# A change to a kernel

A Trainium2 kernel in raw Bass. Each change is traced through the code before it is run; then its result is given, and at the end why.

## The kernel

This version passes the check below. Parts that the changes do not touch are left out, as marked.

~~~python
from contextlib import ExitStack
import numpy as np
import concourse.bass as bass
from concourse import mybir
ALU = mybir.AluOpType
ACT = mybir.ActivationFunctionType
F32 = mybir.dt.float32
I32 = mybir.dt.int32
AX_X = mybir.AxisListType.X
P = 128
B = 2
H = W = 64
L = H * W
N = B * L
TILE = 128
TILES = N // TILE
TPG = 4
GROUPS = TILES // TPG
GPB = GROUPS // B
SPAN = TPG * TILE
O = 256
HALVES = O // P
BRANCHES = [("b4", 7), ("b3", 3), ("b1", 1), ("b2", 1)]
TAPS_OF = [k * k for _, k in BRANCHES]
TAPS = sum(TAPS_OF)
# ... lines 26 to 34 left out
    def __init__(self, eng, sem, base=0):
        self.eng, self.sem, self.base, self.n = eng, sem, base, 0
# ... lines 37 to 49 left out
    def sb(name, shape, dt=F32):
        return ctx.enter_context(nc.sbuf_tensor(f"{tag}_{name}", shape, dt))
    def pb(name, shape, dt=F32):
        return ctx.enter_context(nc.psum_tensor(f"{tag}_{name}", shape, dt))
    def sem(name):
        held.append(nc.alloc_semaphore(f"{tag}_{name}"))
        return held[-1]
# ... lines 57 to 59 left out
        _, _, sem = tools(nc, ctx, "id")
# ... lines 61 to 69 left out
def layer_norm(nc, tag, ident, x_dram, tok_sb, eps, chan_at=None):
    with ExitStack() as ctx:
        sb, pb, sem = tools(nc, ctx, tag)
# ... lines 73 to 82 left out
        loaded = [sem(f"loaded{s}") for s in range(2)]
# ... lines 84 to 96 left out
        def _(sp):
            for s in range(2):
                sp.dma_start(x_in[s][:], x_dram[0, :, s * SPAN:(s + 1) * SPAN]).then_inc(loaded[s], 16)
            for b in range(B):
                with sp.Fori(0, GPB // 2 - (1 if b == 0 else 0)) as i:
                    for s in range(2):
# ... lines 103 to 105 left out
                        sp.dma_start(x_in[s][:], x_dram[b, :, bass.ds(gl * SPAN, SPAN)]).then_inc(loaded[s], 16)
# ... lines 107 to 231 left out
def image_norm(nc, ident, d, table, t):
    x_dram, eps = d["x"], 1e-6
    with ExitStack() as ctx:
        sb, pb, sem = tools(nc, ctx, "ln0")
# ... lines 236 to 247 left out
        x_loaded = [sem(f"x_loaded{s}") for s in range(2)]
# ... lines 249 to 277 left out
        def _(pe):
            pe.sem_inc(back, 2)
            def turn(g, s):
                pe.wait_ge(x_loaded[s], (g + 2 - s) * 8)
# ... lines 282 to 341 left out
        def _(act):
            def load(b, gl, s):
                at = slice(gl * SPAN, (gl + 1) * SPAN) if isinstance(gl, int) else bass.ds(gl * SPAN, SPAN)
                nc.scalar.dma_start(x_in[s][:], x_dram[b, :, at]).then_inc(x_loaded[s], 16)
# ... lines 346 to 374 left out
def deformable(nc, ident, table, t, xp_dram, tap_w, y_dram, stats_sb, mean_sb):
# ... lines 376 to 391 left out
    with ExitStack() as ctx:
        sb, pb, sem = tools(nc, ctx, "df")
# ... lines 394 to 422 left out
        loaded = t.loaded
# ... lines 424 to 445 left out
        summed = sem("summed")
# ... lines 447 to 452 left out
        stored = [sem(f"stored{br}") for br in range(len(BRANCHES))]
# ... lines 454 to 456 left out
        def group_loop(eng, unit, after=lambda g, ring, tap: None):
# ... lines 458 to 472 left out
        def _(sp):
# ... lines 474 to 477 left out
            def load_tap(g, tap, pair):
                sp.wait_ge(multiplied, g * TAPS + tap + 3)
                at = slice(tap, tap + 1) if isinstance(tap, int) else bass.ds(tap, 1)
                sp.dma_start(tapw[pair][:].unsqueeze(1), tap_w[:, at, :]).then_inc(tap_loaded[pair], 16)
            def store(b, gl, br):
                at = slice(gl * SPAN, (gl + 1) * SPAN) if isinstance(gl, int) else bass.ds(gl * SPAN, SPAN)
                sp.wait_ge(acc_free, (b * GPB + gl) * len(BRANCHES) + br + 4)
                for h in range(HALVES):
                    sp.dma_start(y_dram[br][b, h, :, at], y_sb[br][:, h, :]).then_inc(stored[br], 16)
            def settle(b, gl, br):
                sp.wait_ge(stored[br], (b * GPB + gl + 1) * (16 * HALVES))
# ... lines 489 to 528 left out
        def _(pool):
            def unit(g, ring, use, tap, slot, pair):
                n = g * TAPS + tap
                pool.wait_ge(summed, n + 1)
# ... lines 533 to 541 left out
        def _(dve):
# ... lines 543 to 548 left out
            def unit(g, ring, use, tap, slot, pair):
# ... lines 550 to 566 left out
                dve.wait_ge(summed, n + SLOTS)
# ... lines 568 to 572 left out
                nc.vector.tensor_tensor(left, left, part_ps[:, :, 0, :], ALU.add).then_inc(paired, 1)
                nc.vector.tensor_tensor(part_ps[:, :, 1, :], corners[slot][:, :, 1, :], part_ps[:, :, 1, :],
                                        ALU.add).then_inc(paired, 1)
                dve.wait_ge(turned, n + 1)
                dve.wait_ge(paired, 2 * (n + 1))
                nc.vector.tensor_tensor(sampled[pair][:], left, part_ps[:, :, 1, :], ALU.add).then_inc(summed, 1)
# ... lines 579 to 611 left out
            def indices(c, ring):
# ... lines 613 to 625 left out
                v.tensor_tensor(index_sb[:, bass.ds(ring, 1)].rearrange("p o k j -> p (o j) k"),
                                rowi[:], first_of, ALU.add).then_inc(index_ready, 1)
# ... lines 628 to 675 left out
            for b in range(B):
                nc.vector.tensor_reduce(total[:, b:b + 1], t.xpad[:, b, HALO:HALO + H, HALO:HALO + W],
                                        mybir.AxisListType.XY, ALU.add).then_inc(reduced, 1)
            dve.wait_ge(reduced, B)
            nc.vector.tensor_scalar(mean_sb[:], total[:], 1.0 / L, None, ALU.mult).then_inc(averaged, 1)
# ... lines 681 to 691 left out
            dve.sem_inc(summed, SLOTS)
# ... lines 693 to 697 left out
        def _(pe):
# ... lines 699 to 726 left out
            def turn(g, tap, pair):
                n = g * TAPS + tap
                pe.wait_ge(operand, n + 1)
                pe.wait_ge(summed, n + SLOTS + 1)
# ... lines 731 to 751 left out
            for g in range(GROUPS):
                for tap in range(TAPS):
                    turn(g, tap, tap % 2)
                    for half, c in ((0, g + 2), (1, g + 1), (1, g + 2)):
# ... lines 756 to 758 left out
                        at = tap - TAPS if half == 1 and c == g + 2 else tap
# ... lines 760 to 768 left out
        def _(act):
# ... lines 770 to 797 left out
            def weigh(g, use, tap, slot):
                act.wait_ge(dealt, g * TAPS + tap + 1)
                act.wait_ge(gathered[slot], (use + 1) * (16 * TPG))
                for v in range(4):
                    if v == 2:
                        act.wait_ge(summed, g * TAPS + tap + SLOTS)
# ... lines 804 to 859 left out
def group_moments(nc, tag, average, mean, var, gamma, beta, scale, shift, cols, eps):
    with ExitStack() as ctx:
        sb, pb, sem = tools(nc, ctx, tag)
# ... lines 863 to 876 left out
        def _(pe):
            nc.tensor.matmul(ps[0][:, 0:cols], average[:], mean[:], start=True, stop=True).then_inc(averaged, 1)
            nc.tensor.matmul(ps[1][:, 0:cols], average[:], var[:], start=True, stop=True).then_inc(averaged, 1)
            pe.wait_ge(squared, 1)
            nc.tensor.matmul(ps[2][:, 0:cols], average[:], apart[:], start=True, stop=True).then_inc(averaged, 1)
# ... lines 882 to 886 left out
        def _(dve):
# ... lines 888 to 898 left out
            nc.vector.tensor_tensor(gvar[:], gvar[:], ps[2][:, 0:cols], ALU.add).then_inc(spread, 1)
# ... lines 900 to 909 left out
def mix_tokens(nc, d, ident, fused, scale_f, shift_f, x_dram, out_dram, norm_sb):
    E = EXPERTS
    RING = 6
    with ExitStack() as ctx:
        sb, pb, sem = tools(nc, ctx, "mx")
# ... lines 915 to 941 left out
        at = sb("at", [P, TPG, 2])
# ... lines 943 to 950 left out
        out_ps = pb("out_ps", [P, SPAN])
        expert_ps = [pb(f"expert_ps{s}", [P, E, P]) for s in range(2)]
        loaded = sem("loaded")
        cleared = sem("cleared")
        placed = sem("placed")
        x_loaded = [sem(f"x_loaded{r}") for r in range(RING)]
        active = sem("active")
# ... lines 958 to 973 left out
        gated = sem("gated")
# ... lines 975 to 980 left out
        mixed = sem("mixed")
        stored = [sem(f"stored{r}") for r in range(RING)]
        steps = sem("steps")
        block = ctx.enter_context(nc.Block())
        def cols(g):
            return slice(g * SPAN, (g + 1) * SPAN)
# ... lines 987 to 993 left out
        def _(sp):
            def load(g):
                r = g % RING
                if g >= RING:
                    sp.wait_ge(stored[r], 16 * (g // RING))
                    sp.wait_ge(turned2, g - RING + 1)
                sp.dma_start(x[r][:], pixels(x_dram, g)).then_inc(x_loaded[r], 16)
# ... lines 1001 to 1004 left out
            sp.dma_start(router_b[:], d["router_b"].broadcast_to([P, E])).then_inc(loaded, 16)
# ... lines 1006 to 1010 left out
            for g in range(GROUPS):
                sp.wait_ge(mixed, g + 1)
                sp.dma_start(pixels(out_dram, g), x[g % RING][:]).then_inc(stored[g % RING], 16)
                if g + RING - 1 < GROUPS:
                    load(g + RING - 1)
            for r in range(RING):
                sp.wait_ge(stored[r], 16 * len(range(r, GROUPS, RING)))
        @block.gpsimd
        def _(pool):
            for g in range(GROUPS):
                pool.wait_ge(x_loaded[g % RING], 16 * (g // RING + 1))
                pool.wait_ge(active, g + 1)
                nc.gpsimd.tensor_tensor(x[g % RING][:], x[g % RING][:], fused[:, cols(g)], ALU.add).then_inc(x_ready, 1)
        @block.tensor
        def _(pe):
# ... lines 1026 to 1047 left out
            def turn_mixed(g):
                pe.wait_ge(mixed, g + 1)
# ... lines 1050 to 1078 left out
            def turn_gate(g):
                pe.wait_ge(gated, g + 1)
                nc.tensor.transpose(small_ps[0:TPG * E, P:2 * P], gate[g % 2][:].rearrange("p j e -> p (j e)"),
                                    ident[:]).then_inc(gate_turned, 1)
            def add_bias(g):
                pe.wait_ge(gate_kept, g + 1)
                if g >= 1:
                    pe.wait_ge(mixed, g)
# ... lines 1087 to 1126 left out
        def _(act):
            act.wait_ge(cleared, 3)
            def activate(g):
                f = fused[:, cols(g)]
                nc.scalar.activation(f, f, ACT.Relu, bias=shift_f[:, g // GPB:g // GPB + 1],
                                     scale=scale_f[:, g // GPB:g // GPB + 1]).then_inc(active, 1)
# ... lines 1133 to 1142 left out
            def keep_norm(g):
                act.wait_ge(back2, g + 1)
                nc.scalar.activation(norm_sb[:, cols(g)], chan_ps[:], ACT.Copy).then_inc(norm_kept, 1)
# ... lines 1146 to 1173 left out
        def _(dve):
# ... lines 1175 to 1182 left out
            def weigh(g, j):
                t = g * TPG + j
                dve.wait_ge(gated, g + 1)
# ... lines 1186 to 1231 left out
            def shift(g):
                dve.wait_ge(routed, g + 1)
                own.done(v.tensor_tensor(logit[:], small_ps[:, 0:TPG * E].rearrange("p (j e) -> p j e", e=E),
                                         router_b[:].unsqueeze(1).broadcast_to([P, TPG, E]), ALU.add))
# ... lines 1236 to 1241 left out
            def rank(g):
                dve.wait_ge(exped, g + 1)
                own.done(v.tensor_reduce(total[:], ez[:], AX_X, ALU.add))
# ... lines 1245 to 1254 left out
                own.done(v.tensor_reduce(peak[:], top[:, :, 0:2], AX_X, ALU.add))
                own.settle()
                own.done(v.tensor_copy(at[:], top_at[:, :, 0:2]))
                own.done(v.reciprocal(peak[:], peak[:]))
                own.settle()
            def choose_two(g):
                mine = gate[g % 2]
                own.done(v.tensor_tensor(share[:], top[:, :, 0:2],
                                         peak[:].unsqueeze(2).broadcast_to([P, TPG, 2]), ALU.mult))
                numbers = number[:].unsqueeze(1).broadcast_to([P, TPG, E])
# ... lines 1265 to 1267 left out
                own.done(v.tensor_tensor(mine[:], numbers, every(at[:, :, 0]), ALU.is_equal))
                own.done(v.tensor_tensor(pick[:], numbers, every(at[:, :, 1]), ALU.is_equal))
# ... lines 1270 to 1273 left out
                v.tensor_tensor(mine[:], mine[:], pick[:], ALU.add).then_inc(gated, 1)
            def finish(g):
                dve.wait_ge(accumulated, TPG * (g + 1))
                v.tensor_tensor(x[g % RING][:], x[g % RING][:], out_ps[:], ALU.add).then_inc(mixed, 1)
# ... lines 1278 to 1302 left out
def fuse(nc, d, ident, y_dram, stats_sb, mean_sb, x_dram, out_dram, norm_sb):
    with ExitStack() as ctx:
        sb, pb, sem = tools(nc, ctx, "fu")
# ... lines 1306 to 1328 left out
        with ExitStack() as c2:
# ... lines 1330 to 1332 left out
            loaded = sem2("loaded")
# ... lines 1334 to 1350 left out
            def _(dve):
                own = Tally(dve, steps)
                own.done(nc.vector.memset(var[:], 0.0))
                cols = [(b, br, h) for b in range(B) for br in range(len(BRANCHES)) for h in range(HALVES)]
                for n, (b, br, h) in enumerate(cols):
                    own.done(nc.vector.bn_aggr(mvs[:, n, :], stats_sb[:, br, h, (1 + b * GPB) * 6:(1 + (b + 1) * GPB) * 6]))
                own.settle()
                for n, (b, br, h) in enumerate(cols):
# ... lines 1359 to 1369 left out
        with ExitStack() as c2:
# ... lines 1371 to 1378 left out
            active = sem2("active")
# ... lines 1380 to 1397 left out
            def _(act):
# ... lines 1399 to 1407 left out
                for b in range(B):
                    with act.Fori(0, GPB // 2) as i:
                        for s in range(2):
# ... lines 1411 to 1413 left out
                            for t in range(TERMS):
                                c = column(b, t // HALVES, t % HALVES)
                                nc.scalar.activation(y_in[s][t][:], y_in[s][t][:], ACT.Relu,
                                                     bias=shift[:, c:c + 1], scale=scale[:, c:c + 1])\
                                    .then_inc(active, 1)
# ... lines 1419 to 1422 left out
            def _(pe):
# ... lines 1424 to 1428 left out
                with pe.Fori(0, GROUPS // 2) as i:
                    for s in range(2):
                        g = 2 * i + s
                        pe.wait_ge(fused_done, g + 1)
                        for t in range(TERMS):
                            pe.wait_ge(active, g * TERMS + t + 1)
# ... lines 1435 to 1452 left out
        mix_tokens(nc, d, ident, fused, scale_f, shift_f, x_dram, out_dram, norm_sb)
class SampleTiles:
    def __init__(self, nc, ctx):
        sb, _, sem = tools(nc, ctx, "st")
# ... lines 1457 to 1463 left out
        self.loaded = sem("loaded")
# ... lines 1465 to 1475 left out
ZX = 2 * DI // P
# ... lines 1477 to 1485 left out
def project_and_filter(nc, d, ident, norm_sb, u_dram, total_sb, peak_sb, ztotal_sb, zpeak_sb):
# ... lines 1487 to 1493 left out
    RING = 8
# ... lines 1495 to 1498 left out
    with ExitStack() as ctx:
        sb, pb, sem = tools(nc, ctx, "dw")
# ... lines 1501 to 1511 left out
        loaded = sem("loaded")
# ... lines 1513 to 1521 left out
        stored = [sem(f"stored{s}") for s in range(4)]
# ... lines 1523 to 1538 left out
        def _(sp):
            sp.dma_start(in_w[:], d["in_w"]).then_inc(loaded, 16)
            sp.dma_start(dw_w[:], d["dw_w"]).then_inc(loaded, 16)
            for m in range(CHUNKS):
                blk, b, c = item(m)
                sp.wait_ge(filtered, m + 1)
                sp.dma_start(u_dram[blk, b, :, c * SPAN:(c + 1) * SPAN], u[m % 4][:]).then_inc(stored[m % 4], 16)
            for s in range(4):
                sp.wait_ge(stored[s], 16 * (CHUNKS // 4))
        @block.gpsimd
        def _(pool):
            for s in range(2):
                nc.gpsimd.memset(padded[s][:], 0.0).then_inc(cleared, 1)
            for m in range(CHUNKS):
# ... lines 1553 to 1555 left out
                for k in range(1, POOL_TAPS):
                    i = m * POOL_TAPS + k
                    pool.wait_ge(scaled_done, i + 1)
                    if k == 1:
                        nc.gpsimd.tensor_tensor(into, scaled[(i - 1) % RING][:], scaled[i % RING][:],
                                                ALU.add).then_inc(consumed, 2)
                    else:
                        pool.wait_ge(consumed, i)
                        nc.gpsimd.tensor_tensor(into, into, scaled[i % RING][:], ALU.add).then_inc(consumed, 1)
        @block.tensor
        def _(pe):
            pe.wait_ge(loaded, 32)
            pe.wait_ge(cleared, 2)
            def project(m):
# ... lines 1570 to 1572 left out
                nc.tensor.matmul(proj_ps[m % 2][:], in_w[:, blk * P:(blk + 1) * P],
                                 norm_sb[:, b * L + c * SPAN:b * L + (c + 1) * SPAN], start=True, stop=True)\
# ... lines 1575 to 1607 left out
        def _(act):
# ... lines 1609 to 1632 left out
            def add_up(m):
# ... lines 1634 to 1642 left out
                for j in range(TPG):
                    at = b * (TILES // B) + c * TPG + j
                    ins = nc.scalar.activation(junk[m % 2][:, j * P:(j + 1) * P], turn_ps[m % 2][:, j, :], ACT.Copy,
                                               accum_out=ztotal_sb[:, blk - ZX // 2, at:at + 1])
# ... lines 1647 to 1661 left out
        def _(dve):
# ... lines 1663 to 1665 left out
            def peak_z(m):
                blk, b, c = item(m)
                at = b * (TILES // B) + c * TPG
                dve.wait_ge(totalled, m + 1)
                v.tensor_reduce(zpeak_sb[:, blk - ZX // 2, at:at + TPG], turn_ps[m % 2][:], AX_X,
                                ALU.max).then_inc(peaked, 1)
            for first in range(0, CHUNKS, 2):
                both = (first, first + 1)
                for k, tap in enumerate(v_taps[:-1]):
                    for m in both:
# ... lines 1676 to 1681 left out
                        own.done(v.scalar_tensor_tensor(out=into, in0=rows_at(m, *tap), scalar=weight(m, tap),
                                                        in1=into, op0=ALU.mult, op1=ALU.add))
# ... lines 1684 to 1686 left out
                for m in both:
                    dve.wait_ge(steps, own.n - 1 if m == first else own.n - 1)
                    dve.wait_ge(consumed, (m + 1) * POOL_TAPS)
                    own.done(v.tensor_tensor(conv_ps[m % 4][:], conv_ps[m % 4][:], aside[m % 4][:], ALU.add))
                for m in both:
                    dve.wait_ge(steps, own.n - 1 if m == first else own.n)
                    dve.sem_inc(joined, 1)
                    if m >= 4:
                        dve.wait_ge(stored[m % 4], 16 * (m // 4))
                        dve.wait_ge(totalled, m - 3)
                    v.scalar_tensor_tensor(out=image(u[m % 4]), in0=rows_at(m, *v_taps[-1]),
                                           scalar=weight(m, v_taps[-1]), in1=image(conv_ps[m % 4]),
                                           op0=ALU.mult, op1=ALU.add).then_inc(filtered, 1)
# ... lines 1700 to 1708 left out
def attention(nc, d, ident, total_sb, peak_sb, ztotal_sb, zpeak_sb, conv1_sb, zs_dram, gate_dram):
    RED = DI // 16
    with ExitStack() as ctx:
        sb, pb, sem = tools(nc, ctx, "at")
# ... lines 1713 to 1728 left out
        loaded = sem("loaded")
# ... lines 1730 to 1740 left out
        summed = sem("summed")
# ... lines 1742 to 1745 left out
        def _(sp):
# ... lines 1747 to 1752 left out
            sp.dma_start(sides[:, half + L:], zeros[:]).then_inc(written, 16)
            sp.wait_ge(rows_done, 2)
            for k in range(2):
                for b in range(B):
                    t0 = b * (TILES // B)
                    sp.dma_start(zs_dram[k, b, half:half + L].rearrange("(t p) -> t p", p=P),
                                 rows[t0:t0 + TILES // B, k, :]).then_inc(written, 16)
            sp.wait_ge(written, 16 * (2 + 2 * B))
            for k in range(2):
                for b in range(B):
                    t0 = b * (TILES // B)
                    at = zs_dram[k, b]
                    src = bass.AP(tensor=at.tensor, offset=at.offset, ap=[[P, TILES // B], [1, P + SPATIAL - 1]])
                    sp.dma_start(window[t0:t0 + TILES // B, k, :], src).then_inc(windowed, 16)
            sp.wait_ge(gate_done, 1)
            sp.dma_start(gate_dram.rearrange("b (t p) -> (b t) p", p=P), gate[:]).then_inc(written, 16)
# ... lines 1769 to 1786 left out
        def _(act):
# ... lines 1788 to 1791 left out
            nc.scalar.activation(hidden[:].rearrange("p k b -> p (k b)"), ps[0][0:RED, 0:2 * B],
                                 ACT.Silu).then_inc(hidden_done, 1)
# ... lines 1794 to 1796 left out
            act.wait_ge(summed, 2 * SPATIAL)
            nc.scalar.activation(gate[:], acc[:], ACT.Sigmoid).then_inc(gate_done, 1)
        @block.vector
        def _(dve):
# ... lines 1801 to 1803 left out
            own.done(v.tensor_tensor(zmean[:], ztotal_sb[:, 0, :], ztotal_sb[:, 1, :], ALU.add))
# ... lines 1805 to 1807 left out
            for h in range(HALVES):
                own.done(v.tensor_reduce(pooled[:, h, 0, :], total_sb[:, h], AX_X, ALU.add))
                own.done(v.tensor_reduce(pooled[:, h, 1, :], peak_sb[:, h], AX_X, ALU.max))
            own.settle()
            v.tensor_scalar(pooled[:, :, 0, :], pooled[:, :, 0, :], 1.0 / L, None, ALU.mult).then_inc(pool_done, 1)
            dve.wait_ge(hidden_done, 1)
            v.tensor_tensor(both[:], hidden[:, 0, :], hidden[:, 1, :], ALU.add).then_inc(both_done, 1)
# ... lines 1815 to 1821 left out
            for n in range(2 * SPATIAL):
                k, tap = n // SPATIAL, n % SPATIAL
                src = window[:, k, tap:tap + P]
                if n == 0:
                    v.tensor_scalar(acc[:], src, spatial_w[:, 0:1], None, ALU.mult).then_inc(summed, 1)
                else:
                    dve.wait_ge(summed, n)
                    v.scalar_tensor_tensor(out=acc[:], in0=src, scalar=spatial_w[:, n:n + 1], in1=acc[:],
                                           op0=ALU.mult, op1=ALU.add).then_inc(summed, 1)
            own.settle()
def causal(nc, tag, d, b, u_dram, conv1_sb, xs_sb):
    with ExitStack() as ctx:
        sb, _, sem = tools(nc, ctx, tag)
        u = [sb(f"u{h}", [P, CONV1 - 1 + L]) for h in range(HALVES)]
        bias = sb("bias", [P, HALVES])
        loaded = [sem(f"loaded{h}") for h in range(HALVES)]
        cleared = sem("cleared")
        steps = sem("steps")
        summed = sem("summed")
        active = sem("active")
        PARTS = 4
        LP = L // PARTS
        block = ctx.enter_context(nc.Block())
        @block.sync
        def _(sp):
            for h in range(HALVES):
                sp.dma_start(u[h][:, CONV1 - 1:], u_dram[h, b]).then_inc(loaded[h], 16)
            sp.dma_start(bias[:], d["conv1_b"]).then_inc(loaded[0], 16)
        @block.vector
        def _(dve):
# ... lines 1852 to 1855 left out
            for h in range(HALVES):
                dve.wait_ge(loaded[h], 32 if h == 0 else 16)
                for k in range(CONV1):
                    for q in range(PARTS):
# ... lines 1860 to 1864 left out
                        else:
                            dve.wait_ge(steps, n - PARTS + 1)
                            ins = nc.vector.scalar_tensor_tensor(out=dst, in0=src, scalar=w, in1=dst,
                                                                 op0=ALU.mult, op1=ALU.add)
# ... lines 1869 to 1871 left out
        def _(act):
            act.wait_ge(loaded[0], 32)
            for h in range(HALVES):
                for q in range(PARTS):
                    act.wait_ge(steps, h * CONV1 * PARTS + (CONV1 - 1) * PARTS + q + 1)
                    part = xs_sb[:, h, q * LP:(q + 1) * LP]
                    nc.scalar.activation(part, part, ACT.Silu, bias=bias[:, h:h + 1]).then_inc(active, 1)
def step_sizes(nc, tag, d, b, ident, xs_sb, delta_sb, dut_sb, bt_sb, c_dram):
# ... lines 1880 to 1882 left out
    with ExitStack() as ctx:
        sb, pb, sem = tools(nc, ctx, tag)
# ... lines 1885 to 1899 left out
        loaded = sem("loaded")
# ... lines 1901 to 1903 left out
        stored = [sem(f"stored{s}") for s in range(2)]
# ... lines 1905 to 1915 left out
        def cols(c):
            return slice(c * SPAN, (c + 1) * SPAN)
        @block.sync
        def _(sp):
# ... lines 1920 to 1922 left out
            for c in range(GPB):
                sp.wait_ge(kept, c + 1)
                sp.dma_start(c_dram[b, :, cols(c)], low[c % 2][STATES:BC, :]).then_inc(stored[c % 2], 16)
            for s in range(2):
                sp.wait_ge(stored[s], 16 * (GPB // 2))
        @block.tensor
        def _(pe):
            pe.wait_ge(loaded, 16 * 3)
            def project(c):
                if c >= 1:
                    pe.wait_ge(kept, c)
                for h in range(HALVES):
                    m = nc.tensor.matmul(low_ps[0:BC + DT_RANK, :], xproj[:, h, :], xs_sb[:, h, cols(c)],
# ... lines 1936 to 1944 left out
            def turn(c):
# ... lines 1946 to 1949 left out
                for q in range(2):
                    if c >= 1:
                        pe.wait_ge(turn_kept, 2 * (c - 1) + q + 1)
                    for j in range(2):
                        at = (2 * q + j) * TILE
                        for h in range(HALVES):
                            t = nc.tensor.transpose(dut_ps[q][:, j, h * P:(h + 1) * P], du[c % 2][:, h, at:at + TILE],
# ... lines 1957 to 1968 left out
        def _(act):
            act.wait_ge(loaded, 16 * 3)
            act.wait_ge(one_set, 1)
            def keep_low(c):
                act.wait_ge(lowered, c + 1)
                if c >= 2:
                    act.wait_ge(spread, HALVES * (c - 1))
                    act.wait_ge(turned, 2 * (c - 1))
                    act.wait_ge(stored[c % 2], 16 * (c // 2))
# ... lines 1978 to 1994 left out
            def keep_turned(c):
                for q in range(2):
                    act.wait_ge(turned, 2 * c + q + 1)
                    at = c * TPG + 2 * q
                    nc.scalar.activation(dut_sb[:, at:at + 2, :], dut_ps[q][:], ACT.Copy).then_inc(turn_kept, 1)
# ... lines 2000 to 2012 left out
        def _(dve):
# ... lines 2014 to 2017 left out
            for c in range(GPB):
                s = c % 2
                for h in both:
                    dve.wait_ge(exped, HALVES * c + h + 1)
                    own.done(v.tensor_scalar(poly[h][:], e_sb[s][h][:], SERIES[0], SERIES[1], ALU.mult, ALU.add))
                for term in (0.0, *SERIES[2:]):
                    for h in both:
                        dve.wait_ge(steps, own.n - 1)
                        own.done(v.scalar_tensor_tensor(out=poly[h][:], in0=poly[h][:], scalar=term,
                                                        in1=e_sb[s][h][:], op0=ALU.add, op1=ALU.mult))
# ... lines 2028 to 2034 left out
                for h in both:
                    dve.wait_ge(steps, own.n - 1 + h)
                    v.scalar_tensor_tensor(out=delta_sb[:, h, cols(c)], in0=v_sb[s][h][:], scalar=0.0,
                                           in1=poly[h][:], op0=ALU.max, op1=ALU.add).then_inc(stepped, 1)
                if c >= 2:
                    dve.wait_ge(turned, 2 * (c - 1))
                for h in both:
                    dve.wait_ge(stepped, HALVES * c + h + 1)
                    v.tensor_tensor(du[s][:, h, :], delta_sb[:, h, cols(c)], xs_sb[:, h, cols(c)],
# ... lines 2044 to 2048 left out
def scan(nc, tag, d, b, ident, delta_sb, dut_sb, bt_sb, c_dram):
    CHUNKS = L // CHUNK
    LANES = STATES * HALVES
    RING = 4
    with ExitStack() as ctx:
        sb, pb, sem = tools(nc, ctx, tag)
# ... lines 2055 to 2065 left out
        loaded = sem("loaded")
# ... lines 2067 to 2087 left out
        def _(sp):
            sp.dma_start(a_log[:], d["a_log"]).then_inc(loaded, 16)
            def fetch(ch, n, s):
# ... lines 2091 to 2093 left out
                sp.dma_start(c_row[s][:], row.broadcast_to([P, CHUNK])).then_inc(c_loaded[s], 16)
# ... lines 2095 to 2130 left out
        def _(dve):
# ... lines 2132 to 2143 left out
            def advance(ch, n, s):
                k = ch * STATES + n
                for h in range(HALVES):
# ... lines 2147 to 2151 left out
                    v.tensor_tensor_scan(out=state[2 * s + h][:], data0=decay[2 * s + h][:], data1=drive_ps[h][:],
                                         initial=carry[:, bass.ds(n, 1), h], op0=ALU.mult,
                                         op1=ALU.add).then_inc(scanned, 1)
# ... lines 2155 to 2176 left out
                for j in range(TPC):
                    t = nc.tensor.transpose(drive_ps[h][:, j * TILE:(j + 1) * TILE],
                                            product[s][:, j, h * P:(h + 1) * P], ident[:])
                t.then_inc(turned, 1)
            def gather(ch, n, s, h):
                u = (ch * STATES + n) * HALVES + h
                first = isinstance(n, int) and n == 0
                last = isinstance(n, int) and n == STATES - 1
                pe.wait_ge(read_done, u + 1 + RING)
                if first and ch > 0:
                    pe.wait_ge(y_kept, (ch - 1) * HALVES + h + 1)
                for j in sorted(range(TPC), key=lambda j: last and j % 4 == 0):
                    opens, closes = first and j % 4 == 0, last and j % 4 == 0
                    m = nc.tensor.matmul(y_ps[h][:, j, :], read[2 * s + h][:, j * TILE:(j + 1) * TILE], ident[:],
                                         start=opens, stop=closes, is_transpose=True,
                                         skip_group_check=not (opens or closes))
                m.then_inc(added, 1)
            def step(ch, n, s):
                k = ch * STATES + n
                ends = isinstance(n, int) and n == STATES - 1 and ch == CHUNKS - 1
                if not ends:
                    turn(k + 1, 1 - s, 0)
                if not isinstance(n, int) or n > 0:
                    gather(ch, n - 1, 1 - s, 1)
                elif ch > 0:
                    gather(ch - 1, STATES - 1, 1, 1)
                if not ends:
                    turn(k + 1, 1 - s, 1)
                gather(ch, n, s, 0)
            for h in range(HALVES):
                turn(0, 0, h)
            for ch in range(CHUNKS):
                states(pe, ch, step)
            gather(CHUNKS - 1, STATES - 1, 1, 1)
def gate_and_project(nc, tag, d, b, ident, xs_sb, yt_sb, u_dram, gate_dram, x_dram, out_dram):
    with ExitStack() as ctx:
# ... lines 2213 to 2227 stand in the diff
        skipped = sem("skipped")
# ... lines 2229 to 2270 stand in the diff
                dve.wait_ge(turned, c + 1)
                if c >= 2:
                    dve.wait_ge(product, c - 1)
                for h in range(HALVES):
                    v.scalar_tensor_tensor(out=gated[s][:, h, :], in0=xs_sb[:, h, cols(c)], scalar=skip[:, h:h + 1],
# ... lines 2276 to 2286 stand in the diff
                if c + 1 < GPB:
                    weigh(c + 1)
                mix(c)
                if c >= 1:
                    finish(c - 1)
            finish(GPB - 1)
# ... lines 2293 to 2301 stand in the diff
            def turn(c):
                if c >= 2:
                    pe.wait_ge(skipped, HALVES * (c - 1))
                for h in range(HALVES):
                    for j in range(TPG):
                        t = nc.tensor.transpose(y_ps[c % 2][:, h, j * TILE:(j + 1) * TILE],
                                                yt_sb[:, c * TPG + j, h * P:(h + 1) * P], ident[:])
                t.then_inc(turned, 1)
            def project(c):
                s = c % 2
                pe.wait_ge(mixed, c + 1)
                if c >= 2:
                    pe.wait_ge(summed, c - 1)
                for h in range(HALVES):
                    m = nc.tensor.matmul(out_ps[s][:], out_w[:, h, :], gated[s][:, h, :],
                                         start=(h == 0), stop=(h == HALVES - 1))
                m.then_inc(product, 1)
            turn(0)
            turn(1)
            for c in range(GPB):
                project(c)
                if c + 2 < GPB:
                    turn(c + 2)
def convolutions(nc, d, ident, x2, x3):
    def scratch(name, shape):
        return nc.dram_tensor(name, shape, F32, kind="Internal").ap()
    y_dram = [scratch(f"y_{n}", [B, HALVES, P, L]) for n, _ in BRANCHES]
    u_dram = scratch("u", [ZX, B, P, L])
    zs_dram = scratch("zs", [2, B, L + SPATIAL - 1])
    gate_dram = scratch("gate", [B, L])
    c_dram = scratch("c", [B, STATES, L])
    with ExitStack() as ctx:
        sb, _, _ = tools(nc, ctx, "l1")
        conv1_sb = sb("conv1", [P, HALVES, B, CONV1])
        stats_sb = sb("stats", [P, len(BRANCHES), HALVES, (GROUPS + 1) * 6])
        mean_sb = sb("mean", [P, B])
        layer0_conv(nc, d, ident, y_dram, stats_sb, mean_sb)
        with ExitStack() as c1:
# ... lines 2340 to 2347 left out
            project_and_filter(nc, d, ident, norm_sb, u_dram, total_sb, peak_sb, ztotal_sb, zpeak_sb)
            attention(nc, d, ident, total_sb, peak_sb, ztotal_sb, zpeak_sb, conv1_sb, zs_dram, gate_dram)
        for b in range(B):
            sweep(nc)
            with ExitStack() as c1:
                sb1, _, _ = tools(nc, c1, f"l1i{b}")
                xs_sb = sb1("xs", [P, HALVES, L])
                causal(nc, f"ca{b}", d, b, u_dram, conv1_sb, xs_sb)
                dut_sb = sb1("dut", [P, TILES // B, DI])
                with ExitStack() as c2:
                    sb2, _, _ = tools(nc, c2, f"l1s{b}")
                    delta_sb = sb2("delta", [P, HALVES, L])
# ... lines 2360 to 2362 left out
                gate_and_project(nc, f"gp{b}", d, b, ident, xs_sb, dut_sb, u_dram, gate_dram, x2, x3)
    sweep(nc)
SPECIALISTS = 64
HIDDEN = 512
HCH = HIDDEN // P
EPG = 4
EGROUPS = SPECIALISTS // EPG
WSLOTS = 4
# ... lines 2371 to 2373 left out
def choose(nc, d, ident, norm_sb, tok_sb, chosen, pooled_sb, w1, w2, w_loaded):
    with ExitStack() as ctx:
        sb, pb, sem = tools(nc, ctx, "ch")
        gate_w = sb("gate_w", [P, B, P])
        gate_b = sb("gate_b", [P, 1])
        prob = sb("prob", [P, L])
        taken = sb("taken", [P, L])
# ... lines 2381 to 2388 left out
        loaded = sem("loaded")
# ... lines 2390 to 2405 left out
        def _(sp):
            sp.wait_ge(cleared, 1)
            for b in range(B):
                rows = slice(b * SPECIALISTS, (b + 1) * SPECIALISTS)
                sp.dma_start(gate_w[:, b, rows], d["gate_w"]).then_inc(loaded, 16)
                sp.dma_start(gate_b[rows, :], d["gate_b"]).then_inc(loaded, 16)
            for s in range(WSLOTS):
                expert_weights(sp, d, w1, w2, w_loaded, s, s)
        @block.tensor
        def _(pe):
            pe.wait_ge(loaded, 16 * 2 * B)
            with pe.Fori(0, GPB // 2) as i:
                for s in range(2):
                    c = 2 * i + s
                    pe.wait_ge(kept, c + 1)
                    for b in range(B):
                        m = nc.tensor.matmul(logit_ps[s][:], gate_w[:, b, :],
                                             norm_sb[:, bass.ds(b * L + c * SPAN, SPAN)],
# ... lines 2424 to 2482 left out
def specialists(nc, d, ident, pooled_sb, back_sb, w1, w2, w_loaded):
    ROWS = B * EPG
    with ExitStack() as ctx:
        sb, pb, sem = tools(nc, ctx, "sx")
# ... lines 2487 to 2494 left out
        out_ps = [pb(f"out_ps{s}", [P, EPG * P]) for s in range(2)]
# ... lines 2496 to 2501 left out
        active = sem("active")
# ... lines 2503 to 2508 left out
        def _(sp):
# ... lines 2510 to 2513 left out
            with sp.Fori(0, TURNS - 1) as i:
                for s in range(WSLOTS):
                    g = (i + 1) * WSLOTS + s
                    sp.wait_ge(second_done, g - WSLOTS + 1)
                    expert_weights(sp, d, w1, w2, w_loaded, g, s)
        @block.gpsimd
        def _(pool):
            pool.wait_ge(cleared, B + 1)
            for g in range(EGROUPS):
                pool.wait_ge(out_done, g + 3)
                for b in range(B):
                    at = b * SPECIALISTS + g * EPG
                    nc.gpsimd.dma_start(back_sb[b][at:at + EPG, :], out_sb[g % 2][b:b + 1, :]
# ... lines 2527 to 2530 left out
        def _(pe):
            def first(g, s, use):
                pe.wait_ge(w_loaded[s], (use + 1) * 32)
# ... lines 2534 to 2538 left out
            def turn(g, s):
                pe.wait_ge(pre_done, g + 3)
                pe.wait_ge(active, g + 1)
# ... lines 2542 to 2545 left out
            def second(g, s):
                pe.wait_ge(active, g + 3)
                pe.wait_ge(out_done, g + 1)
                for e in range(EPG):
                    for j in range(HCH):
                        m = nc.tensor.matmul(out_ps[s % 2][0:B, e * P:(e + 1) * P], hid[s % 2][:, j, e::EPG],
# ... lines 2552 to 2563 left out
        def _(dve):
# ... lines 2565 to 2575 left out
            def bias_first(g, s):
# ... lines 2577 to 2579 left out
                v.tensor_tensor(pre[s][:], hid_ps[s][0:ROWS, :], bias1[:, g, :], ALU.add).then_inc(pre_done, 1)
            def bias_second(g, s):
# ... lines 2582 to 2584 left out
                v.tensor_tensor(out_sb[s][:], out_ps[s][0:B, :], bias2[:, g * EPG * P:(g + 1) * EPG * P],
                                ALU.add).then_inc(out_done, 1)
# ... lines 2587 to 2592 left out
        def _(act):
            act.sem_inc(active, 2)
            for g in range(EGROUPS):
# ... lines 2596 to 2599 left out
                nc.scalar.activation(hid[s][:].rearrange("p j r -> p (j r)"), turn_ps[s][:, 0:HCH * ROWS],
                                     ACT.Gelu).then_inc(active, 1)
def give_back(nc, chosen, back_sb, x_dram, out_dram):
    with ExitStack() as ctx:
        sb, pb, sem = tools(nc, ctx, "gb")
        x = [sb(f"x{s}", [P, 2 * SPAN]) for s in range(4)]
        ps = [pb(f"ps{s}", [P, 2, SPAN]) for s in range(4)]
        loaded = [sem(f"loaded{s}") for s in range(4)]
        product = sem("product")
        summed = sem("summed")
        stored = sem("stored")
        block = ctx.enter_context(nc.Block())
        PARTS = L // (2 * SPAN)
        @block.sync
        def _(sp):
            for b in range(B):
                for q in range(PARTS):
                    n = b * PARTS + q
                    at = slice(q * 2 * SPAN, (q + 1) * 2 * SPAN)
                    if n >= 4:
                        m = n - 4
                        sp.wait_ge(summed, m + 1)
                        mb, mq = m // PARTS, m % PARTS
                        sp.dma_start(out_dram[mb, :, mq * 2 * SPAN:(mq + 1) * 2 * SPAN], x[m % 4][:])\
                            .then_inc(stored, 16)
                        sp.wait_ge(stored, 16 * (m + 1))
                    sp.dma_start(x[n % 4][:], x_dram[b, :, at]).then_inc(loaded[n % 4], 16)
            for m in range(B * PARTS - 4, B * PARTS):
                sp.wait_ge(summed, m + 1)
                mb, mq = m // PARTS, m % PARTS
                sp.dma_start(out_dram[mb, :, mq * 2 * SPAN:(mq + 1) * 2 * SPAN], x[m % 4][:]).then_inc(stored, 16)
            sp.wait_ge(stored, 16 * B * PARTS)
        @block.tensor
        def _(pe):
            for b in range(B):
                for q in range(PARTS):
                    n = b * PARTS + q
                    if n >= 4:
                        pe.wait_ge(summed, n - 3)
                    for k in range(2):
                        at = (2 * q + k) * SPAN
                        m = nc.tensor.matmul(ps[n % 4][:, k, :], back_sb[b][:], chosen[:, at:at + SPAN],
# ... lines 2642 to 2644 left out
        def _(dve):
            for n in range(B * PARTS):
                dve.wait_ge(loaded[n % 4], 16 * (n // 4 + 1))
                dve.wait_ge(product, n + 1)
                nc.vector.tensor_tensor(x[n % 4][:], x[n % 4][:], ps[n % 4][:].rearrange("p k n -> p (k n)"),
                                        ALU.add).then_inc(summed, 1)
def layer1_ffn(nc, d, ident, x3, out):
    with ExitStack() as ctx:
        sb, _, sem = tools(nc, ctx, "l1f")
        chosen = sb("chosen", [P, L])
# ... lines 2655 to 2658 left out
        w_loaded = [sem(f"w_loaded{s}") for s in range(WSLOTS)]
        with ExitStack() as c1:
# ... lines 2661 to 2665 left out
            choose(nc, d, ident, norm_sb, tok_sb, chosen, pooled_sb, w1, w2, w_loaded)
        specialists(nc, d, ident, pooled_sb, back_sb, w1, w2, w_loaded)
        give_back(nc, chosen, back_sb, x3, out)
def build(nc, d, out):
    x2, x3 = [nc.dram_tensor(f"x{n}", [B, P, L], F32, kind="Internal").ap() for n in (2, 3)]
    RETIRED.clear()
    with ExitStack() as ctx:
        sb, _, _ = tools(nc, ctx, "main")
# ... lines 2674 to 2684 left out
def shape_constants():
    token = np.arange(TILE)
    base = np.zeros((P, 2, TAPS), np.float32)
    at = 0
    for _, k in BRANCHES:
        for tap in range(k * k):
            base[:, 0, at] = token // W + tap // k - k // 2
            base[:, 1, at] = token % W + tap % k - k // 2
            at += 1
    rows = np.tile((2.0 * (np.arange(TILES) % (TILES // B))).astype(np.float32), (P, 1))
    return base, rows
def laid_out(i):
    i = {k: np.asarray(v) for k, v in i.items()}
    d = {"x": i["x"].reshape(B, P, L)}
    c = "L0_conv_"
    for name, key in (("b4", "ow4"), ("b3", "ow3"), ("b1", "ow1"), ("b2", "ow2")):
        cols = conv_columns(i[f"{c}{name}_offw"], i[f"{c}{name}_modw"])
        d[key] = cols if cols.shape[1] > 1 else cols[:, 0, 0]
# ... lines 2703 to 2715 left out
    at = np.arange(P)
    for name, size in (("average16", O // 16), ("average8", P // 16)):
        d[name] = ((at[:, None] // size == at[None] // size) / size).astype(np.float32)
# ... lines 2719 to 2739 left out
    d["skip"] = halves(i[m + "D"])
    d["out_w"] = halves(i[m + "out_proj_w"].T)
# ... lines 2742 to 2764 left out
~~~

## The check

Each version is built for the chip and then run in the instruction-level simulator with its race detector on. The run must end, and the outputs must be finite and agree with the reference within bounds. A version can fail by a data race, a semaphore race, a deadlock, NaN or inf, wrong values, a read of memory that it has not written, or a refusal by the build. The simulator fills memory that was never written with NaN and refuses most reads of bytes that still belong to an earlier tile.

## Change 1, to the kernel above

~~~diff
--- before.py
+++ after.py
@@ -2213,15 +2213,16 @@
         sb, pb, sem = tools(nc, ctx, tag)
         out_w = sb("out_w", [P, HALVES, P])
         skip = sb("skip", [P, HALVES])
-        att = [sb(f"att{s}", [P, SPAN]) for s in range(2)]
-        z = [sb(f"z{s}", [P, HALVES, SPAN]) for s in range(2)]
+        att = sb("att", [P, L])
+        z = sb("z", [P, HALVES, L])
         gated = [sb(f"gated{s}", [P, HALVES, SPAN]) for s in range(2)]
-        x = [sb(f"x{s}", [P, SPAN]) for s in range(3)]
+        x = sb("x", [P, L])
         y_ps = [pb(f"y_ps{s}", [P, HALVES, SPAN]) for s in range(2)]
         out_ps = [pb(f"out_ps{s}", [P, SPAN]) for s in range(2)]
         w_loaded = sem("w_loaded")
-        loaded = [sem(f"loaded{s}") for s in range(2)]
-        x_loaded = [sem(f"x_loaded{s}") for s in range(3)]
+        att_loaded = sem("att_loaded")
+        z_loaded = [sem(f"z_loaded{c}") for c in range(GPB)]
+        x_loaded = [sem(f"x_loaded{q}") for q in range(GPB // 2)]
         weighed = sem("weighed")
         active = sem("active")
         turned = sem("turned")
@@ -2229,42 +2230,41 @@
         mixed = sem("mixed")
         product = sem("product")
         summed = sem("summed")
-        stored = [sem(f"stored{s}") for s in range(3)]
+        stored = sem("stored")
         block = ctx.enter_context(nc.Block())
         def cols(c):
             return slice(c * SPAN, (c + 1) * SPAN)
         @block.sync
         def _(sp):
-            def load(c):
-                s = c % 2
-                if c >= 2:
-                    sp.wait_ge(mixed, c - 1)
-                sp.dma_start(att[s][:], gate_dram[b:b + 1, cols(c)].broadcast_to([P, SPAN])).then_inc(loaded[s], 16)
-                for h in range(HALVES):
-                    sp.dma_start(z[s][:, h, :], u_dram[HALVES + h, b, :, cols(c)]).then_inc(loaded[s], 16)
-                if c >= 3:
-                    sp.wait_ge(stored[c % 3], 16 * (c // 3))
-                sp.dma_start(x[c % 3][:], x_dram[b, :, cols(c)]).then_inc(x_loaded[c % 3], 16)
-            def store(c):
+            def load_z(c):
+                sp.dma_start(z[:, :, cols(c)], u_dram[HALVES:2 * HALVES, b, :, cols(c)].rearrange("h p n -> p h n"))\
+                    .then_inc(z_loaded[c], 16)
+            def load_x(q):
+                at = slice(2 * q * SPAN, 2 * (q + 1) * SPAN)
+                sp.dma_start(x[:, at], x_dram[b, :, at]).then_inc(x_loaded[q], 16)
+            load_z(0)
+            sp.dma_start(att[:, 0:SPAN], gate_dram[b:b + 1, 0:SPAN].broadcast_to([P, SPAN])).then_inc(att_loaded, 16)
+            sp.dma_start(skip[:], d["skip"]).then_inc(w_loaded, 16)
+            sp.dma_start(out_w[:], d["out_w"]).then_inc(w_loaded, 16)
+            load_z(1)
+            sp.dma_start(att[:, SPAN:], gate_dram[b:b + 1, SPAN:].broadcast_to([P, L - SPAN])).then_inc(att_loaded, 16)
+            load_x(0)
+            for c in range(2, GPB):
+                load_z(c)
+                if c % 2 == 1:
+                    load_x(c // 2)
+            for c in range(GPB):
                 sp.wait_ge(summed, c + 1)
-                sp.dma_start(out_dram[b, :, cols(c)], x[c % 3][:]).then_inc(stored[c % 3], 16)
-            load(0)
-            sp.dma_start(out_w[:], d["out_w"]).then_inc(w_loaded, 16)
-            sp.dma_start(skip[:], d["skip"]).then_inc(w_loaded, 16)
-            load(1)
-            for c in range(GPB):
-                if c + 2 < GPB:
-                    load(c + 2)
-                store(c)
-            for s in range(3):
-                sp.wait_ge(stored[s], 16 * len(range(s, GPB, 3)))
+                sp.dma_start(out_dram[b, :, cols(c)], x[:, cols(c)]).then_inc(stored, 16)
+            sp.wait_ge(stored, 16 * GPB)
         @block.vector
         def _(dve):
             v = nc.vector
             def weigh(c):
-                s = c % 2
-                dve.wait_ge(loaded[s], (c // 2 + 1) * 16 * (1 + HALVES))
-                v.tensor_tensor(z[s][:], z[s][:], att[s][:].unsqueeze(1).broadcast_to([P, HALVES, SPAN]),
+                dve.wait_ge(att_loaded, 16 if c == 0 else 32)
+                dve.wait_ge(z_loaded[c], 16)
+                v.tensor_tensor(z[:, :, cols(c)], z[:, :, cols(c)],
+                                att[:, cols(c)].unsqueeze(1).broadcast_to([P, HALVES, SPAN]),
                                 ALU.mult).then_inc(weighed, 1)
             def mix(c):
                 s = c % 2
@@ -2276,11 +2276,11 @@
                                            in1=y_ps[s][:, h, :], op0=ALU.mult, op1=ALU.add).then_inc(skipped, 1)
                 dve.wait_ge(active, c + 1)
                 dve.wait_ge(skipped, HALVES * (c + 1))
-                v.tensor_tensor(gated[s][:], z[s][:], gated[s][:], ALU.mult).then_inc(mixed, 1)
+                v.tensor_tensor(gated[s][:], z[:, :, cols(c)], gated[s][:], ALU.mult).then_inc(mixed, 1)
             def finish(c):
                 dve.wait_ge(product, c + 1)
-                dve.wait_ge(x_loaded[c % 3], 16 * (c // 3 + 1))
-                v.tensor_tensor(x[c % 3][:], x[c % 3][:], out_ps[c % 2][:], ALU.add).then_inc(summed, 1)
+                dve.wait_ge(x_loaded[c // 2], 16)
+                v.tensor_tensor(x[:, cols(c)], x[:, cols(c)], out_ps[c % 2][:], ALU.add).then_inc(summed, 1)
             weigh(0)
             dve.wait_ge(w_loaded, 32)
             for c in range(GPB):
@@ -2293,9 +2293,8 @@
         @block.scalar
         def _(act):
             for c in range(GPB):
-                s = c % 2
                 act.wait_ge(weighed, c + 1)
-                nc.scalar.activation(z[s][:], z[s][:], ACT.Silu).then_inc(active, 1)
+                nc.scalar.activation(z[:, :, cols(c)], z[:, :, cols(c)], ACT.Silu).then_inc(active, 1)
         @block.tensor
         def _(pe):
             pe.wait_ge(w_loaded, 32)
~~~

### Trace

1. The diff, hunk by hunk.
 - Allocation: `att`, `z` and `x` turn from rings of `SPAN` columns into one whole-image tile each. `loaded` (2) becomes `att_loaded` (1) and `z_loaded` (8). `x_loaded` goes from 3 to `GPB // 2` = 4.
 - `stored` goes from 3 semaphores to 1.
 - SP program: `load(c)`/`store(c)` are replaced by all loads up front and then all stores. `z` arrives as one DMA per chunk, `x` as one per two chunks, and `att` as two DMAs.
 - `weigh`: waits on `att_loaded` and `z_loaded[c]`; operands become column slices.
 - `mix`, `finish`, and the scalar `Silu`: operands become column slices; `finish` waits on `x_loaded[c // 2]`.

2. Constants: L = 4096, N = 8192, TILES = 64, GROUPS = 16, GPB = 8, SPAN = 512, HALVES = 2. DI is not printed as a number, but `dut_ps[q][:, j, h * P:(h + 1) * P]` and HALVES give 256, so `ZX = 2 * DI // P` is 4.

3. Space, per partition. `att` is 4096 × 4 = 16384 bytes, `z` 32768, `x` 16384, `gated` 2 × 4096 = 8192, `out_w` 1024, `skip` 8: about 73 KiB, where the old form took about 27 KiB. Alive beside it are `xs_sb` (32 KiB), `dut_sb` (32 KiB) and `stats_sb` (3264 bytes). `delta_sb` belongs to `c2`, whose `with` ends before `gate_and_project` if the indentation is read as printed. That makes about 140 KiB plus the residents of `build`, lines left out. Against about 208 KiB there is a wide margin for the visible part; the total cannot be formed exactly. PSUM tiles do not change.

4. Does the semaphore count overflow? The old block held 1 + 2 + 3 + 7 + 3 = 16; the new holds 1 + 1 + 8 + 4 + 7 + 1 = 22. Growth is 6 per call, with `sweep(nc)` between the images. Its body is left out, so the sum cannot be formed; the growth is small.

5. Is the `z` DMA well formed? `u_dram[HALVES:2 * HALVES, b, :, cols(c)]` is [2, 128, 512], rearranged to [128, 2, 512]. The destination `z[:, :, cols(c)]` has the same shape, with dim 0 over partitions, an h step of 4096 elements inside the row, and a contiguous last dim of 512. It is legal, and h = 0, 1 pick blocks 2 and 3 as the removed `u_dram[HALVES + h, ...]` did. Each chunk has its own semaphore, so `dve.wait_ge(z_loaded[c], 16)` can only be met by that one DMA. Closed.

6. `x`: `load_x(q)` for q = 0 covers columns 0 to 1023, and q = 1, 2, 3 are issued at c = 3, 5, 7, so all four are loaded. `finish(7)` waits on `x_loaded[3]` at 16: one DMA, full count. `finish` writes `x[:, cols(c)]`, then SP waits for `summed` c + 1 and stores exactly those columns. No later load touches them, so dropping the `stored` wait before a load exposes nothing.

7. `stored`: eight DMAs of 16 on one semaphore, waited only as `sp.wait_ge(stored, 16 * GPB)` = 128, the sum of all of them. Nothing partial is waited for. Closed.

8. `w_loaded`: `skip` and `out_w` are both in flight, and both waits are for 32, the full total. The swapped issue order is harmless.

9. `att_loaded`. The producers are
 `sp.dma_start(att[:, 0:SPAN], ...).then_inc(att_loaded, 16)` and `sp.dma_start(att[:, SPAN:], ...).then_inc(att_loaded, 16)`.
 The consumer is `dve.wait_ge(att_loaded, 16 if c == 0 else 32)`.
 For c = 1 to 7 the value 32 is the whole total and is sound. For c = 0 the value is 16. Can only the first DMA raise it to 16?
 Between the two, SP issues `skip`, `out_w` and `load_z(1)`, none with a wait. No `sp.wait_ge` stands anywhere before the store loop, so the second `att` DMA can be in flight while the first is.

10. Does the shared SP queue order them? The Trainium skill's DMA page says completion is not FIFO per issuing engine and that a semaphore gets its 16 as separate increments from the SDMA engines. It warns about exactly two DMAs in flight on one semaphore: the later one's early increments can fill up the count of the earlier. Both destinations span 128 partitions, so both use 16 engines. For instance, 15 increments from the first and 1 from the second make 16 while one engine's eight partitions of `att[:, 0:SPAN]` have not landed.

11. Does another wait cover `weigh(0)`? The next line is `dve.wait_ge(z_loaded[0], 16)`, on a DMA issued before the first `att`; it says nothing about `att`. `dve.wait_ge(w_loaded, 32)` comes after `weigh(0)` in the program. So the read of `att[:, 0:512]` in `weigh(0)` rests solely on a threshold that increments of two unordered DMAs can meet. The suspicion holds.

12. Compare the thresholds elsewhere. The old `weigh` waited for `(c // 2 + 1) * 16 * (1 + HALVES)`, the total of all loads into that slot, and the next load into the slot waited for `mixed`. `causal` waits for 32 on `loaded[0]` with two DMAs on it. These name full totals, and the new 16 does not.

13. Compute chain. `weigh(c)` writes the chunk of `z` and increments `weighed`; the scalar engine waits for `weighed` c + 1, applies `Silu` in place and increments `active`; `mix(c)` waits for `active` c + 1 and multiplies. Chunks are disjoint, so `weigh(c + 1)` does not touch what `Silu` of c touches. `gated[s]` still waits for `product` c − 1, and `out_ps[s]` for `summed` c − 1. Sound for c = 0, 4 and 7.

14. Deadlock: loads carry no waits, stores wait on `summed` 1 to 8, and vector work depends on loads only. No cycle. The broadcast operand of `att[:, cols(c)]` over HALVES has the old shape, all in SBUF.

15. Weighing: space, shapes, `z`, `x` and `stored` show no fault. The one fault is the partial wait of 16 on `att_loaded` with two unordered DMAs behind it, present on every build of the program. The unordered read of `att` is its consequence; the wait itself, which different increments can meet, is the more direct description. The forecast is that the race detector reports a semaphore race.

Verdict before the run: it fails with a semaphore race (chance of passing: 10 in 100).

### Result

The version failed with a semaphore race.

~~~text
SemaphoreRace: DVE (I-54709) waits for semaphore $138 gp0_att_loaded >= 16, which can be met by SP (I-54674) (incremented it to 16) and also by SP (I-54678) (incremented it to 32): on hardware the wait may pass after either.
~~~

## Trying a fix

Steps 9 to 11 found this fault. In the message, $138 is gp0_att_loaded; SP I-54674, "incremented it to 16", is the DMA into att[:, 0:SPAN]; SP I-54678, "incremented it to 32", is the one into att[:, SPAN:]; DVE I-54709 is the wait for 16 in weigh(0). Each DMA needs its own semaphore.

~~~diff
--- before.py
+++ after.py
@@ -2221,5 +2221,5 @@
         out_ps = [pb(f"out_ps{s}", [P, SPAN]) for s in range(2)]
         w_loaded = sem("w_loaded")
-        att_loaded = sem("att_loaded")
+        att_loaded = [sem(f"att_loaded{s}") for s in range(2)]
         z_loaded = [sem(f"z_loaded{c}") for c in range(GPB)]
         x_loaded = [sem(f"x_loaded{q}") for q in range(GPB // 2)]
@@ -2244,9 +2244,9 @@
                 sp.dma_start(x[:, at], x_dram[b, :, at]).then_inc(x_loaded[q], 16)
             load_z(0)
-            sp.dma_start(att[:, 0:SPAN], gate_dram[b:b + 1, 0:SPAN].broadcast_to([P, SPAN])).then_inc(att_loaded, 16)
+            sp.dma_start(att[:, 0:SPAN], gate_dram[b:b + 1, 0:SPAN].broadcast_to([P, SPAN])).then_inc(att_loaded[0], 16)
             sp.dma_start(skip[:], d["skip"]).then_inc(w_loaded, 16)
             sp.dma_start(out_w[:], d["out_w"]).then_inc(w_loaded, 16)
             load_z(1)
-            sp.dma_start(att[:, SPAN:], gate_dram[b:b + 1, SPAN:].broadcast_to([P, L - SPAN])).then_inc(att_loaded, 16)
+            sp.dma_start(att[:, SPAN:], gate_dram[b:b + 1, SPAN:].broadcast_to([P, L - SPAN])).then_inc(att_loaded[1], 16)
             load_x(0)
             for c in range(2, GPB):
@@ -2262,5 +2262,5 @@
             v = nc.vector
             def weigh(c):
-                dve.wait_ge(att_loaded, 16 if c == 0 else 32)
+                dve.wait_ge(att_loaded[0 if c == 0 else 1], 16)
                 dve.wait_ge(z_loaded[c], 16)
                 v.tensor_tensor(z[:, :, cols(c)], z[:, :, cols(c)],
~~~

Each att semaphore now has one producer, and 16 is its full count. weigh(0) reads only the first 512 columns; every later chunk lies in the second DMA. The other new waits, on z_loaded, x_loaded, w_loaded and stored, already name full totals. The block takes 23 semaphores instead of 22, and the first message may have hidden a later fault in the strided z slices, but their chunks are disjoint. A pass is expected. Chance of passing: 93 in 100.

The patched version passed the check.

The run confirms that the race report is gone and that the check finds no other fault behind it. The patch cures the fault: of the two `att` loads `weigh(0)` still waits for the first alone, and only one semaphore is added. It gives up no overlap and no part of the change. "Each DMA needs its own semaphore" is too strong, since a wait for 32 at every c would also name the full sum. The patched version was not run on a chip.

## Why change 1 failed

The deciding rule comes from the Trainium skill's page on DMA: two DMAs in flight on one semaphore can together meet a threshold meant for the first. Before the change, each wait in `weigh` named the total of all loads into its slot, and `sp.wait_ge(mixed, c - 1)` held back the next load into that slot.

A run on a chip could be harmed too: the skill records, from one test program on trn2, partitions of a fresh chunk read stale with a shared semaphore. `weigh(0)` could then multiply by gate values not yet landed. No chip run of this kernel is shown.

The trace in hindsight. The forecast was right, and by the true cause; steps 9 to 11 decided it. Step 14 is false in its words "vector work depends on loads only": `mix` also waits for `turned`, `active` and, from c = 2, `product`, and `finish` waits for `product`. Its finding of no cycle still stands for the patched version. Steps 3 and 4 rested on left-out residents of `build` and the body of `sweep`; step 2 inferred DI. The patched version keeps the large tiles and holds 23 semaphores in this block instead of 22, so the doubts on space and semaphore count are settled.

To carry over. When a change puts several DMAs that can be in flight together on one semaphore, check that every wait names their full sum; a smaller threshold meant for the first is safe only where the increments it does not count are ordered after that wait or after the increments it does count. Where neither order exists, wait for the full sum or give the first DMA a semaphore of its own.
